# A change to a kernel

A Trainium2 kernel in raw Bass. Each change is traced through the code before it is run; then its result is given, and at the end why.

## The inputs

From the reference program:

~~~python
kernel_name = 'mk_lm_tower_d1_tok_ids768_r4_114790'
~~~

The reference program's inputs, by name, type and shape:

~~~text
x: int32 [4, 512]
L0_tok_tables: float32 [8, 4096, 24]
L0_tok_ln_scale: float32 [192]
L0_tok_ln_bias: float32 [192]
L0_attn_qkv_w: float32 [576, 192]
L0_attn_qkv_b: float32 [576]
L0_attn_proj_w: float32 [192, 192]
L0_attn_proj_b: float32 [192]
L0_ffn_gate_w: float32 [8, 192]
L0_ffn_w1: float32 [8, 192, 768]
L0_ffn_b1: float32 [8, 768]
L0_ffn_w2: float32 [8, 768, 192]
L0_ffn_b2: float32 [8, 192]
~~~

## The kernel

This version passes the check below. Parts that the changes do not touch are left out, as marked.

~~~python
from collections import Counter
from contextlib import ExitStack
import concourse.bass as bass
from concourse import mybir
F32 = mybir.dt.float32
BF16 = mybir.dt.bfloat16
I32 = mybir.dt.int32
U32 = mybir.dt.uint32
ALU = mybir.AluOpType
ACT = mybir.ActivationFunctionType
AX_X = mybir.AxisListType.X
P = 128
B, N, C = 4, 512, 192
NH, D = 12, 16
BUCKETS = 4096
CT = N // P
TILES = B * CT
KC, KW = 2, 96
GH = 4
GB = NH // GH
NG = B * GB
GC = GH * D
Q_PARTS, K_PARTS = "HMHMHL", "HHMMLH"
Q_ORDER, K_ORDER = (0, 2, 4, 1, 3, 5), (0, 1, 5, 2, 3, 4)
SD = len(Q_PARTS) * D
SLOTS = (4, 2)
UG = 2 * GH
VW = D + 1
E, HID = 8, 768
HC = HID // P
TOPK = 2
NBLK = (B * N * TOPK) // P + E - 1
DUMP = B * N
QSCALE = D ** -0.5
SIM_SCALE = 10.0
RING = 6
PRING = 12
XRING = 4
AHEAD = 8
LOOP_END = 32
W1W = HID + HID // 2
HB = HC // 2
OFF_C, OFF_E = 11, 54
PROJ = ("q_proj", "k_proj", "c_proj")
NORM = ("stats", "moments", "rstd")
IN_NORMS = [("embed_norm", x) for x in (*NORM, "centre", "affine")] + [("attn_stats", x) for x in NORM]
def schedule():
    ev = []
    def at(t, rank, kind, *args):
        ev.append((t, rank, kind, args))
    for b in range(B):
        a = GB * UG * b
        first, last = b == 0, b == B - 1
        for i, (norm, part) in enumerate(IN_NORMS):
            at({0: -9, 1: -3 + i / 10}.get(b, a - 40 + i * 1.25), 1, norm, b, part)
        at(-8 if first else a - 21, 0, "attn_norm", b)
        for j in range(2):
            h = j / 2
            at(-7 + h if first else a - 16.5 + h, 0, "x_transpose", b, j)
            at(-4 + h if first else a - 11 + j, 0, "v_proj", b, j)
        for i, kind in enumerate(PROJ):
            at(-6 + i if first else a - 15 + 1.25 * i, 0, kind, b)
            at(-5.7 + i if first else a - 14 + 1.25 * i, 1, "mid", kind, b)
        d = a + GB * UG - UG + OFF_C + UG + 4.25
        f = a + GB * UG - UG + OFF_E + UG + 5
        for j in range(2):
            h = j / 2
            at(d + h, 6, "o_transpose", b, 0, j)
            at(d + 1.5 + 2 * h, 6, "proj_norm", b, j)
            at(d + (3.5 if last else 8) + h, 6, "t_transpose", b, j)
            at(d + (4 if last else 8.75) + h, 6, "mid", "t_transpose", b, j)
            at(f + h, 6, "o_transpose", b, 1, j)
            at(f + 2.25 + h, 6, "proj_out", b, j)
            at(f + 9 + h, 6, "gate_transpose", b, j)
        at(d + 2.6 if last else d + 2.8, 6, "unit_tokens", b, "squares")
        at(f + 3, 6, "out_norm", b, "stats")
        at(f + 3.5, 6, "out_norm", b, "moments")
        at(d + 2.7 if last else d + 3.2, 6, "unit_tokens", b, "rstd")
        at(f + 4, 6, "out_norm", b, "rstd")
        at(d + 2.8 if last else d + 5, 6, "unit_tokens", b, "scale")
        at(f + 5.3, 6, "out_norm", b, "apply")
        at(f + 12, 6, "gate_logits", b)
    for g in range(NG):
        a = UG * g
        b = g // GB
        ready = GB * UG * b + GB * UG - UG + OFF_C + UG + 4.5 + (4.6 if b == B - 1 else 8.4)
        for r in range(len(Q_PARTS)):
            if g == 0:
                at(-4.7 if r < 3 else -3.2, 1, "load_qk", g, r)
            else:
                at(-3 + g if g < GB else a - (12.5 if g % GB else 8) + r / 2, 1, "load_qk", g, r)
            at(max(ready, a + OFF_E - 8) + r / 2, 7, "load_sim", g, r)
        for q in range(UG):
            for j in range(2):
                at(a + q + j / 2, 2, "max_unit", g, q, j)
                at(a + OFF_C + q + j / 2 - 0.25, 3, "exp_unit", g, q, j)
                at(a + OFF_E + q + j / 2, 4, "sim_unit", g, q, j)
            at(a + OFF_E + q + 1.25, 0, "mask", g, q)
        at(a + UG + 0.25, 5, "max_row", g)
        for c in range(CT):
            at(a + OFF_C + 4 + 2 * c, 5, "pv", g, c, 0)
            at(a + OFF_E + 4 + 2 * c, 5, "pv", g, c, 1)
        at(a + OFF_C + UG + 2, 1, "save", g, 0)
        at(a + OFF_E + UG + 2.75, 1, "save", g, 1)
        at(a + OFF_C + UG + 3.25, 5, "normalise", g, 0)
        at(a + OFF_E + UG + 4, 5, "normalise", g, 1)
    ev.sort(key=lambda e: (e[0], e[1]))
    return [(kind, args) for _, _, kind, args in ev]
PLACE = {
    ('embed_norm', 'stats'): (
        0, 10, 60, 179),
    ('embed_norm', 'moments'): (
        1, 16, 65, 207),
    ('embed_norm', 'rstd'): (
        2, 27, 72, 231),
    ('embed_norm', 'centre'): (
        3, 34, 82, 233),
    ('load_qk',): (
        4, 5, 6, 12, 15, 17, 19, 20, 21, 22, 23, 25, 28, 29, 30, 31, 32, 42, 104, 111, 112, 113, 120, 123, 124, 132,
        136, 137, 143, 158, 174, 181, 185, 186, 189, 194, 246, 251, 265, 271, 274, 280, 287, 292, 293, 297, 302, 304,
        342, 348, 351, 352, 356, 362, 429, 483, 491, 497, 505, 511, 522, 523, 527, 538, 546, 560, 616, 617, 623, 631,
        639, 640),
    ('embed_norm', 'affine'): (
        7, 37, 91, 245),
    ('attn_stats', 'stats'): (
        8, 38, 96, 260),
    ('attn_stats', 'moments'): (
        9, 41, 108, 266),
    ('attn_stats', 'rstd'): (
        11, 44, 148, 272),
    ('attn_norm',): (
        13, 45, 175, 344),
    ('x_transpose',): (
        14, 18, 53, 64, 205, 212, 377, 384),
    ('q_proj',): (
        24, 67, 218, 399),
    ('mid', 'q_proj'): (
        26, 74, 224, 418),
    ('k_proj',): (
        33, 71, 222, 412),
    ('c_proj',): (
        35, 80, 234, 416),
    ('mid', 'k_proj'): (
        36, 78, 226, 421),
    ('v_proj',): (
        39, 43, 84, 92, 242, 249, 504, 514),
    ('mid', 'c_proj'): (
        40, 89, 241, 434),
    ('max_unit',): (
        46, 47, 48, 49, 50, 51, 52, 54, 55, 56, 57, 58, 59, 61, 62, 63, 66, 68, 69, 73, 75, 76, 77, 79, 81, 86, 87,
        90, 94, 97, 99, 101, 105, 107, 110, 116, 119, 122, 127, 128, 131, 134, 139, 140, 145, 146, 150, 152, 155, 157,
        161, 162, 167, 168, 171, 173, 178, 180, 184, 188, 193, 197, 199, 201, 203, 208, 209, 210, 217, 220, 223, 227,
        230, 232, 239, 240, 247, 252, 254, 257, 259, 263, 269, 273, 278, 282, 286, 289, 291, 296, 299, 301, 308, 310,
        313, 318, 320, 322, 327, 331, 335, 338, 339, 346, 350, 354, 357, 358, 363, 367, 372, 376, 383, 387, 392, 395,
        402, 406, 409, 415, 422, 426, 432, 433, 442, 445, 451, 454, 462, 466, 471, 476, 482, 488, 495, 500, 509, 516,
        521, 528, 534, 537, 545, 550, 557, 563, 573, 577, 582, 586, 589, 594, 599, 601, 608, 612, 621, 626, 633, 637,
        645, 648, 655, 658, 663, 666, 672, 675, 678, 680, 693, 694, 707, 708, 714, 717, 725, 729, 737, 744, 749, 753,
        759, 764, 770, 773, 780, 784, 789, 791, 798, 804),
    ('max_row',): (
        70, 115, 164, 216, 268, 326, 393, 486, 572, 656, 736, 820),
    ('exp_unit',): (
        83, 85, 88, 93, 95, 98, 100, 103, 106, 109, 114, 118, 121, 125, 126, 130, 133, 135, 138, 144, 147, 149, 151,
        154, 156, 160, 163, 166, 169, 170, 172, 177, 182, 183, 187, 192, 195, 196, 200, 204, 206, 213, 214, 215, 219,
        221, 225, 229, 235, 237, 238, 244, 248, 253, 255, 258, 262, 267, 275, 276, 279, 284, 288, 290, 295, 300, 303,
        307, 309, 311, 315, 319, 321, 325, 330, 334, 337, 343, 345, 349, 353, 355, 359, 364, 366, 371, 375, 379, 390,
        398, 400, 401, 405, 411, 414, 423, 425, 431, 436, 441, 444, 450, 453, 461, 465, 470, 477, 481, 487, 494, 499,
        512, 515, 520, 526, 533, 542, 544, 549, 555, 562, 568, 576, 581, 585, 592, 593, 597, 600, 606, 611, 619, 625,
        632, 635, 644, 647, 653, 654, 662, 664, 671, 674, 679, 685, 690, 692, 700, 705, 713, 716, 723, 732, 735, 743,
        746, 752, 758, 761, 769, 772, 778, 781, 786, 794, 797, 803, 808, 812, 814, 817, 828, 831, 833, 837, 841, 845,
        850, 853, 858, 862, 867, 868, 873, 875, 880, 886, 887, 891, 893, 898, 901),
    ('pv', 0): (
        102, 117, 129, 141, 153, 165, 176, 190, 202, 211, 228, 236, 256, 270, 285, 305, 317, 332, 347, 361, 378, 396,
        417, 437, 455, 489, 503, 529, 551, 578, 595, 614, 641, 659, 676, 697, 720, 739, 760, 785, 790, 827, 838, 854,
        870, 884, 897, 911),
    ('save', 0): (
# ... lines 176 to 239 left out
def group(kind, args):
    if kind == "pv":
        return kind, args[2]
    if kind in ("save", "normalise", "o_transpose"):
        return kind, args[1]
    if kind == "mid":
        return kind, args[0]
    return (kind, *(a for a in args[1:] if isinstance(a, str)))
def order():
    ev = [None] * sum(len(places) for places in PLACE.values())
    seen = Counter()
    for kind, args in schedule():
        name = group(kind, args)
        ev[PLACE[name][seen[name]]] = (kind, args)
        seen[name] += 1
    return ev
EVENTS = order()
PSUM_KINDS = ("x_transpose", *PROJ, "v_proj", "max_unit", "max_row", "exp_unit", "normalise",
              "o_transpose", "proj_norm", "t_transpose", "sim_unit", "proj_out", "gate_transpose", "gate_logits")
UNIT = {ev: k for k, ev in enumerate(e for e in EVENTS if e[0] in PSUM_KINDS)}
SPLIT = {ev: k for k, ev in enumerate(e for e in EVENTS if e[0] in (*PROJ, "t_transpose"))}
def unit(kind, *args):
    return UNIT[(kind, args)]
def build(nc, ids, table, ln_scale, ln_bias, qkv_wt, qkv_b, proj_wt, proj_b, proj_wt_n, proj_b_n, gate_wt, w1, b1, w2, b2, out):
    ctx = ExitStack()
    with ctx:
        def sb(name, shape, dt=F32):
            return ctx.enter_context(nc.sbuf_tensor(name, shape, dt))
        def sem(name):
            return ctx.enter_context(nc.semaphore(name))
        x2_rows = nc.dram_tensor("x2_rows", (B * N, 2 * P), F32).ap()
        ident = sb("ident", [P, P])
        ids_sb = sb("ids_sb", [P, TILES], I32)
        rows_sb = sb("rows_sb", [P, TILES], I32)
        H = sb("H", [P, TILES, C])
        X = sb("X", [P, CT, C])
# ... lines 276 to 290 left out
        LG = sb("LG", [P, TILES, E])
# ... lines 292 to 294 left out
        def carve(arena, pos, free):
            v = arena[:, pos[0]:pos[0] + free]
            pos[0] += free
            return v
        P1 = carve(arena1, at1, PRING * N).rearrange("p (s n) -> p s n", s=PRING)
        XT = carve(arena1, at1, KC * N).rearrange("p (k n) -> p k n", k=KC)
        WQKV = carve(arena1, at1, KC * 3 * C).rearrange("p (k m) -> p k m", k=KC)
        PART = N // 2
        arena3 = sb("arena3", [P, 15 * PART + 2 * KC * N])
        PARTS = {nm: arena3[:, i * PART:(i + 1) * PART].bitcast(BF16)
                 for i, nm in enumerate(r + part for r in ("q", "k", "c", "t0", "t1") for part in "HML")}
        RESTS = 2 * KC
        REST = [arena3[:, 15 * PART + i * N:15 * PART + (i + 1) * N] for i in range(RESTS)]
        late_stacks = [sb(f"late_stacks{i}", [P, GH * N], BF16)[:, :] for i in range(SLOTS[0] + 1)]
        QS = [[carve(arena1, at1, GH * N // 2)[0:SD + 2].bitcast(BF16).rearrange("p (h n) -> p h n", h=GH) if i < 3
               else late_stacks[4][0:SD + 2].rearrange("p (h n) -> p h n", h=GH) for i in range(SLOTS[0])],
              [sb(f"QS1_{i}", [SD, GH, N], BF16)[:, :, :] for i in range(SLOTS[1])]]
        KS = [[late_stacks[i][0:SD + 2].rearrange("p (h n) -> p h n", h=GH) for i in range(SLOTS[0])],
# ... lines 313 to 318 left out
        V = [carve(arena2, at2, CT * NH * VW).rearrange("p (c h w) -> p c h w", c=CT, h=NH) for _ in range(B)]
        P2 = carve(arena2, at2, PRING * N).rearrange("p (s n) -> p s n", s=PRING)
        ACCS = carve(arena2, at2, 2 * N).rearrange("p (s n) -> p s n", s=2)
        O = [sb(f"O{ps}", [P, CT, C]) for ps in range(2)]
        OT = sb("OT", [P, KC, N])
        b1_sb = sb("b1_sb", [P, E, HC])
        xg_sb = sb("xg_sb", [P, XRING, 2 * P])
        T = sb("T", [P, CT, C])
        SQ = sb("SQ", [P, CT, C])
        PW = sb("PW", [KW + 1, KC, C])
        PWN = sb("PWN", [KW + 1, KC, C])
        GT = sb("GT", [KW, KC, E])
        MX = sb("MX", [P, 2, 4 * GH])
        MRH = sb("MRH", [4 * GH, 2, P], BF16)
        MRM = sb("MRM", [4 * GH, 2, P], BF16)
# ... lines 334 to 363 left out
        NQ = TOPK * TILES
        HQ = NQ // 2
# ... lines 366 to 383 left out
        HT = [v.rearrange("p (k t) -> p k t", k=HC) for v in (*(carve(arena3, at3, HID) for _ in range(2)),
# ... lines 385 to 387 left out
        XG = [xg_sb[:, i, :] for i in range(XRING)]
        XGT = [OT[:, :, i * P:(i + 1) * P] for i in range(2)]
        Y = [T[:, 2 + i, :] for i in range(2)]
        psum = ctx.enter_context(nc.psum_tensor("psum", [P, 8, N], F32))
        acc = [psum[:, 6, :], psum[:, 7, :]]
        def slot(k):
            return psum[:, k % RING, :]
        by_expert = psum[:, 6, 0:E * (TILES + 1)].rearrange("p (e t) -> p e t", e=E)
        def slot_tiles(k):
            return psum[:, k % RING, 0:2 * C].rearrange("p (c d) -> p c d", c=2)
        hid_ps = [[psum[:, 2 * i + hc // HB, hc % HB * P:(hc % HB + 1) * P] for hc in range(HC)] for i in range(2)]
        xgt_ps = [psum[:, 4 + i, 0:KC * P].rearrange("p (k t) -> p k t", k=KC) for i in range(2)]
        y_ps = [psum[:, 6 + i, 0:C] for i in range(2)]
        ids_in, lnw_in, wqkv_in, pw_in, gt_in = (sem(s) for s in ("ids_in", "lnw_in", "wqkv_in", "pw_in", "gt_in"))
        ident_set, consts_set, ones_set, stack_ones_set, rows_ready = (
            sem(x) for x in ("ident_set", "consts_set", "ones_set", "stack_ones_set", "rows_ready"))
        gathered = [sem(f"gathered0_{c}") for c in range(CT)] + [sem(f"gathered{b}") for b in range(1, B)]
        filled = [sem(f"psum_filled{s}") for s in range(RING)]
        freed = [sem(f"psum_freed{s}") for s in range(RING)]
        hi_written, mid_written, lo_written, row_hi = (sem(x) for x in ("hi_written", "mid_written", "lo_written", "row_hi"))
        x_ready = sem("x_ready")
# ... lines 409 to 434 left out
        def wait_filled(e, k):
            e.wait_ge(filled[k % RING], k // RING + 1)
        def wait_consumed(e, k):
            e.wait_ge(freed[k % RING], k // RING + 1)
        def split_of(kind, args):
            return f"t{args[1]}" if kind == "t_transpose" else kind[0]
        def split_source(role, g):
            kind = "t_transpose" if role == "T" else "c_proj" if g % GB == 2 else f"{role.lower()}_proj"
            return kind, ((g // GB, 1 if g % GB == 2 else 0) if role == "T" else (g // GB,))
        def part_rows(role, part, g):
            source = split_source(role, g)
            half = g % GB if g % GB < 2 else int(role != "Q")
            return PARTS[split_of(*source) + part][GC * half:GC * half + GC, :]
        LOADS = 16 * len(Q_PARTS)
        def lo_part(eng, kind, *args):
            n = SPLIT[(kind, args)]
            part = split_of(kind, args)
            eng.wait_ge(mid_written, n + 1)
            eng.tensor_tensor(PARTS[part + "L"], REST[n % RESTS], PARTS[part + "M"], ALU.subtract).then_inc(lo_written, 1)
        def load_part(eng, g, r, ps, dst, role, parts, done):
            n = SPLIT[split_source(role, g)]
            eng.wait_ge({"H": hi_written, "M": mid_written, "L": lo_written}[parts[r]], n + 1)
            last_reader = ("exp_unit", "sim_unit")[ps]
            if g >= SLOTS[ps]:
                wait_filled(eng, unit(last_reader, g - SLOTS[ps], UG - 1, 1))
            eng.dma_start(dst[g % SLOTS[ps]][r * D:(r + 1) * D, :, :].rearrange("d h n -> d (h n)"),
                          part_rows(role, parts[r], g)).then_inc(done[g % SLOTS[ps]], 16)
        def wait_past(e, s_, v):
            if not isinstance(v, int) or v > 0:
                e.wait_ge(s_, v)
        def over_pairs(eng, step):
            for j in range(0, XRING, 2):
                step(j, j)
            with eng.Fori(1, LOOP_END // XRING) as turn_no:
                for r in range(0, XRING, 2):
                    step(XRING * turn_no + r, r)
            for j in range(LOOP_END, NBLK, 2):
                step(j, j % XRING)
        def pair(j):
            return [j + h for h in range(2) if not isinstance(j, int) or j + h < NBLK]
        with nc.Block() as block:
            @block.sync
            def _(sp):
                sp.dma_start(ids_sb[:, :].rearrange("p (b c) -> p b c", b=B),
                             ids.rearrange("b (p c) -> p b c", c=CT)).then_inc(ids_in, 16)
                sp.dma_start(scale_b[:, :], ln_scale.partition_broadcast(P)).then_inc(lnw_in, 16)
                sp.dma_start(bias_b[:, :], ln_bias.partition_broadcast(P)).then_inc(lnw_in, 16)
                sp.dma_start(WQKV[0:KW], qkv_wt.rearrange("(k p) m -> p k m", k=KC)).then_inc(wqkv_in, 16)
                sp.dma_start(WQKV[KW:KW + 1, 0, :], qkv_b.unsqueeze(0)).then_inc(wqkv_in, 16)
                sp.dma_start(PW[0:KW], proj_wt.rearrange("(k p) m -> p k m", k=KC)).then_inc(pw_in, 16)
                sp.dma_start(PW[KW:KW + 1, 0, :], proj_b.unsqueeze(0)).then_inc(pw_in, 16)
                sp.dma_start(PWN[0:KW], proj_wt_n.rearrange("(k p) m -> p k m", k=KC)).then_inc(pw_in, 16)
                sp.dma_start(PWN[KW:KW + 1, 0, :], proj_b_n.unsqueeze(0)).then_inc(pw_in, 16)
                sp.dma_start(b1_sb[:, :, :], b1).then_inc(b1_in, 16)
                sp.dma_start(GT[:, :, :], gate_wt.rearrange("(k p) e -> p k e", k=KC)).then_inc(gt_in, 16)
                for kind, args in EVENTS:
                    if kind == "load_qk":
                        g, r = args
                        load_part(sp, g, Q_ORDER[r], 0, QS[0], "Q", Q_PARTS, qk_loaded["q"])
                    elif kind == "max_row":
                        g, = args
                        wait_consumed(sp, unit("max_row", g))
                        for r, m in enumerate((MRH, MRM)):
                            sp.dma_start(QS[0][g % SLOTS[0]][SD + r:SD + r + 1, :, :].rearrange("o h n -> o (h n)"),
                                         m[:, g % 2, :]).then_inc(row_loaded[g % SLOTS[0]], 16)
                    elif kind == "load_sim":
                        g, r = args
                        load_part(sp, g, Q_ORDER[r], 1, QS[1], "T", Q_PARTS, sim_loaded["q"])
                        if args == (NG - 1, len(Q_PARTS) - 1):
                            sp.wait_ge(pv_done[0], CT * NG)
                            for e in range(E):
                                sp.dma_start(w1_sb[:, e, 0:HID], w1[e, 0:P, :]).then_inc(w1_in, 16)
                            for h in range(2):
                                sp.dma_start(w1_sb[h * P // 2:(h + 1) * P // 2, :, HID:W1W],
                                             w1[:, P:C, h * HID // 2:(h + 1) * HID // 2].rearrange("e p h -> p e h")).then_inc(w1_in, 16)
                            sp.wait_ge(zeros_set, 1)
                            for i in range(2):
                                sp.dma_start(out[DUMP + i * P:DUMP + (i + 1) * P, :], zeros[:, :]).then_inc(dump_in, 16)
                    elif kind == "normalise" and args == (NG - 1, 1):
                        wait_filled(sp, unit("normalise", NG - 1, 1))
                        sp.wait_ge(pv_done[0], CT * NG)
                        for e in range(E):
                            sp.dma_start(w2_sb[:, e], w2[e].rearrange("(k p) d -> p k d", p=P)).then_inc(w2_in, 16)
                    elif kind == "out_norm" and args[1] == "apply":
                        b = args[0]
                        sp.wait_ge(x2_ready, b + 1)
                        rows, tiles = x2_rows.rearrange("(p t) d -> p t d", t=TILES), slice(CT * b, CT * (b + 1))
                        sp.dma_start(rows[:, tiles, 0:C], X2[:, :, :]).then_inc(x2_stored, 16)
                        sp.dma_start(rows[:, tiles, C:2 * P], X2[:, :, P:C]).then_inc(x2_stored, 16)
                        sp.dma_start(out[0:B * N, :].rearrange("(p t) d -> p t d", t=TILES)[:, tiles, :],
                                     H[:, tiles, :]).then_inc(h_stored, 16)
                sp.wait_ge(lists_ready, 1)
                sp.dma_start(b2_b, b2.partition_broadcast(P)).then_inc(b2_in, 16)
                for i in range(2):
                    sp.wait_ge(scattered[i], 16 * ((NBLK + 1 - i) // 2))
            @block.gpsimd
            def _(pool):
                pool.memset(ident[:, :], 0.0).then_inc(pool_step, 1)
                pool.wait_ge(pool_step, 1)
                pool.affine_select(out=ident[:, :], in_=ident[:, :], compare_op=ALU.not_equal, fill=1.0, base=0,
                                   pattern=[[-1, P]], channel_multiplier=1).then_inc(ident_set, 1)
                pool.wait_ge(rows_ready, 1)
                def look_up(b):
                    for t in range(CT * b, CT * (b + 1)):
                        pool.indirect_dma_start(H[:, t, :], None, table,
                                                bass.IndirectOffsetOnAxis(ap=rows_sb[:, t:t + 1], axis=0)
                                                ).then_inc(gathered[t] if b == 0 else gathered[CT + b - 1], 16)
# ... lines 542 to 578 left out
                def gather(j):
                    if j >= XRING:
                        pool.wait_ge(xgt_filled, j - XRING + 1)
                    pool.indirect_dma_start(XG[j % XRING], None, x2_rows,
                                            bass.IndirectOffsetOnAxis(ap=slot_token[:, j:j + 1], axis=0)
                                            ).then_inc(xg_loaded[j % XRING], 16)
# ... lines 585 to 600 left out
            def _(act):
                logs = [0]
                def inverse_root(dst, log, src, eps):
                    act.activation(log, src, ACT.Ln, bias=eps).then_inc(log_done, 1)
                    logs[0] += 1
                    act.wait_ge(log_done, logs[0])
                    return act.activation(dst, log, ACT.Exp, scale=-0.5)
                act.preload_act_table_set("natural_log_exp_and_others")
                act.wait_ge(eps_set, 1)
                for kind, args in EVENTS:
# ... lines 611 to 638 left out
                    k = unit(kind, *args)
                    done = freed[k % RING]
                    s = slot(k)
                    if kind == "x_transpose":
                        b, j = args
# ... lines 644 to 702 left out
                def step(j0, r0):
                    for h, j in enumerate(pair(j0)):
                        e = act.value_load(blk_expert[0:1, bass.ds(j, 1)], min_val=0, max_val=E - 1)
                        act.wait_ge(hid_filled, j + 1)
                        wait_past(act, y_filled, j - XRING + 1)
                        for hc in range(HC):
                            last = act.activation(HT[r0 + h][:, hc, :], hid_ps[h][hc], ACT.Gelu,
                                                  bias=b1_sb[:, bass.ds(e, 1), hc:hc + 1].rearrange("p o h -> p (o h)"))
                        last.then_inc(hid_done, 1)
# ... lines 712 to 715 left out
            def _(dve):
                steps = [0]
                def link(ins):
                    steps[0] += 1
                    ins.then_inc(dve_step, 1)
                    dve.wait_ge(dve_step, steps[0])
                chain_at = {}
                def chain(name, ins):
                    steps[0] += 1
                    chain_at[name] = steps[0]
                    ins.then_inc(dve_step, 1)
                def norm_part(name, part, mean_var, src, done, fetched=None):
                    if part == "stats":
                        for c in range(CT):
                            if fetched is not None:
                                dve.wait_ge(fetched[c], 16)
                            last = dve.bn_stats(stats[name][:, c, :], src[:, c, :])
                        chain(name, last)
                    elif part == "moments":
                        dve.wait_ge(dve_step, chain_at[name])
                        for c in range(CT):
                            last = dve.bn_aggr(mean_var[:, c, :], stats[name][:, c, :])
                        last.then_inc(done, 1)
                def refine(root, term, x, add):
                    link(dve.scalar_tensor_tensor(term, root, -0.5, root, ALU.mult, ALU.mult))
                    link(dve.scalar_tensor_tensor(term, x, add, term, ALU.add, ALU.mult))
                    link(dve.scalar_tensor_tensor(root, term, 1.5, root, ALU.add, ALU.mult))
                def norm_apply(dst, src, mean_var, rstd):
                    for c in range(src.shape[1]):
                        last = dve.tensor_scalar(dst[:, c, :], src[:, c, :], mean_var[:, c, 0:1], rstd[:, c:c + 1],
                                                 ALU.subtract, ALU.mult)
                    return last
# ... lines 748 to 753 left out
                for kind, args in EVENTS:
# ... lines 755 to 803 left out
                    elif kind in (*PROJ, "t_transpose"):
                        n = SPLIT[(kind, args)]
                        dve.wait_ge(hi_written, n + 1)
                        if n >= RESTS:
                            dve.wait_ge(lo_written, n - RESTS + 1)
                        dve.tensor_tensor(REST[n % RESTS], slot(k), PARTS[split_of(kind, args) + "H"], ALU.subtract).then_inc(freed[k % RING], 1)
                    elif kind == "max_unit":
                        g, q, j = args
# ... lines 812 to 814 left out
                        wait_filled(dve, k)
                        dve.tensor_reduce(MX[:, g % 2, CT * i + c:CT * i + c + 1], slot(k), AX_X, ALU.max
                                          ).then_inc(freed[k % RING], 1)
                    elif kind == "max_row":
                        g, = args
                        dve.wait_ge(row_hi, g + 1)
                        dve.scalar_tensor_tensor(MRM[:, g % 2, :], slot(k)[0:4 * GH, 0:P], -1.0,
                                                 MRH[:, g % 2, :], ALU.mult, ALU.subtract
                                                 ).then_inc(freed[k % RING], 1)
                    elif kind == "mask":
                        g, q = args
# ... lines 826 to 830 left out
                    elif kind == "normalise":
                        g, ps = args
                        wait_filled(dve, k)
                        v = slot(k).rearrange("p (c h w) -> p c h w", c=CT, h=GH)
                        link(dve.reciprocal(rec[:, :, :], v[:, :, :, D]))
                        if g % GB == 0:
# ... lines 837 to 839 left out
                        dve.tensor_tensor(o, v[:, :, :, 0:D], rec[:, :, :].unsqueeze(3).to_broadcast([P, CT, GH, D]),
                                          ALU.mult).then_inc(freed[k % RING], 1)
                    elif kind == "unit_tokens":
                        b, part = args
# ... lines 844 to 856 left out
                    elif kind == "proj_out":
                        b, j = args
                        h = H[:, CT * b + 2 * j:CT * b + 2 * j + 2, :]
                        wait_filled(dve, k)
                        dve.tensor_tensor(h, slot_tiles(k), h, ALU.add).then_inc(freed[k % RING], 1)
                    elif kind == "out_norm":
                        b, part = args
# ... lines 864 to 876 left out
                    elif kind == "gate_logits":
                        b, = args
                        wait_filled(dve, k)
                        dve.tensor_copy(LG[:, CT * b:CT * (b + 1), :],
                                        slot(k)[:, 0:CT * E].rearrange("p (c e) -> p c e", e=E)).then_inc(freed[k % RING], 1)
                def per_expert(v):
                    return v.unsqueeze(2).to_broadcast([P, TILES, E])
                a, bb, rest = (rt[nm][:, :, :] for nm in ("a", "b", "rest"))
                m, p0, p1, total = (col[nm][:, :] for nm in ("m", "p0", "p1", "s"))
                oh = [top_oh[:, n, :, :] for n in range(TOPK)]
                dve.wait_ge(acc_saved[0], NG)
                dve.memset(by_expert[:, :, 0], 0.0).then_inc(prefix_zeroed, 1)
                dve.wait_ge(iotas_set, 1)
                wait_consumed(dve, unit("gate_logits", B - 1))
                link(dve.tensor_reduce(m, LG[:, :, :], AX_X, ALU.max))
                dve.tensor_tensor(a, LG[:, :, :], per_expert(m), ALU.subtract).then_inc(shifted, 1)
                dve.wait_ge(exped, 1)
                link(dve.scalar_tensor_tensor(a, bb, 1.0, expert_rank[:, :, :], ALU.is_ge, ALU.mult))
                link(dve.tensor_reduce(m, a, AX_X, ALU.min))
                link(dve.tensor_tensor(oh[0], a, per_expert(m), ALU.is_equal))
                link(dve.scalar_tensor_tensor(rest, oh[0], -4.0, bb, ALU.mult, ALU.add))
                link(dve.tensor_reduce(p1, rest, AX_X, ALU.max))
                link(dve.tensor_tensor(a, rest, per_expert(p1), ALU.is_equal))
                link(dve.tensor_tensor(a, a, expert_rank[:, :, :], ALU.mult))
                link(dve.tensor_reduce(m, a, AX_X, ALU.min))
                link(dve.tensor_tensor(oh[1], a, per_expert(m), ALU.is_equal))
                dve.tensor_tensor(chose[:, :, :].rearrange("p e t -> p t e"), oh[0], oh[1], ALU.add).then_inc(chosen, 1)
                link(dve.tensor_reduce(total, bb, AX_X, ALU.add))
                link(dve.reciprocal(p0, total))
                link(dve.tensor_tensor(p1, p1, p0, ALU.mult))
                dve.wait_ge(counted, 1)
                by_tile = prefix[:, :, 0:TILES]
                link(dve.tensor_tensor_scan(prefix[:, :, :].rearrange("p e t -> p (e t)"), not_first[:, :, :].rearrange("p e t -> p (e t)"),
                                            psum[:, 6, 0:E * (TILES + 1)], 0.0, ALU.mult, ALU.add))
                cnt, end, base = (exp8[nm][:, :] for nm in ("n", "end", "base"))
                link(dve.tensor_scalar(exp8_i[:, :], prefix[:, :, TILES], float(P - 1), None, ALU.add))
                link(dve.tensor_scalar(exp8_i[:, :], exp8_i[:, :], P.bit_length() - 1, None, ALU.arith_shift_right))
                link(dve.tensor_copy(cnt, exp8_i[:, :]))
                link(dve.tensor_tensor_scan(end, ones[:, 0:E], cnt, 0.0, ALU.mult, ALU.add))
                link(dve.tensor_tensor(base, end, cnt, ALU.subtract))
                link(dve.scalar_tensor_tensor(by_tile, base.unsqueeze(2).to_broadcast([P, E, TILES]), float(P), by_tile, ALU.mult, ALU.add))
                link(dve.tensor_tensor(a, psum[:, 0, 0:P].rearrange("p (e t) -> p t e", e=E), by_tile.rearrange("p e t -> p t e"), ALU.add))
                link(dve.tensor_tensor(placed[:, :, :, :], top_oh[:, :, :, :], a.unsqueeze(1).to_broadcast([P, TOPK, TILES, E]), ALU.mult))
                link(dve.tensor_reduce(place[:, :, :], placed[:, :, :, :], AX_X, ALU.add))
                link(dve.tensor_copy(place_i[:, :, :], place[:, :, :]))
                link(dve.tensor_scalar(part_i[:, :, :], place_i[:, :, :], P.bit_length() - 1, None, ALU.arith_shift_right))
                link(dve.tensor_copy(blk_b[:, :, :], part_i[:, :, :]))
                blk = blk_b[:, :, :].rearrange("p n t -> p (n t)")
                dve.tensor_tensor(oh_blk, block_no_b[:, :].unsqueeze(1).to_broadcast([P, NQ, NBLK]),
                                  blk.unsqueeze(2).to_broadcast([P, NQ, NBLK]), ALU.is_equal).then_inc(blocks_marked, 1)
                dve.wait_ge(blocks_marked, 1)
                for n in range(TOPK):
                    dve.tensor_tensor(tag[:, n * TILES:(n + 1) * TILES, 1, :], oh_blk[:, n * TILES:(n + 1) * TILES, :],
                                      tile_no[:, :].unsqueeze(2).to_broadcast([P, TILES, NBLK]), ALU.mult).then_inc(tags_ready, 1)
                link(dve.tensor_scalar(part_i[:, :, :], place_i[:, :, :], P - 1, None, ALU.bitwise_and))
                link(dve.tensor_copy(row_f[:, :, :], part_i[:, :, :]))
                rows = row_f[:, :, :].rearrange("p n t -> p (n t)")
                for q in range(NQ):
                    dve.tensor_scalar(oh_row[q // HQ][:, q % HQ, :], slot_no[:, :], rows[:, q:q + 1], None, ALU.is_equal).then_inc(row_ready, 1)
                dve.wait_ge(listed, 1)
                tok = slot_tmp
                link(dve.tensor_copy(slot_weight[:, :], psum[:, 2, NBLK:2 * NBLK]))
                link(dve.tensor_tensor(tok, psum[:, 2, 0:NBLK], slot_weight[:, :], ALU.add))
                dve.tensor_scalar(slot_token[:, :], tok, -1.0, 0.0, ALU.add, ALU.max).then_inc(tokens_ready, 1)
                for i in range(2):
                    odd = slice(i, NBLK, 2)
                    last = dve.tensor_scalar(slot_dump[:, odd], tok[:, odd], 0.0, dump_1[:, i:i + 1], ALU.is_equal, ALU.mult)
                link(last)
                dve.scalar_tensor_tensor(slot_dest[:, :], tok, -1.0, slot_dump, ALU.add, ALU.add)
                link(dve.tensor_tensor(blk_ge, block_no[0:1, :].unsqueeze(2).to_broadcast([1, NBLK, E]),
                                       end[0:1, :].unsqueeze(1).to_broadcast([1, NBLK, E]), ALU.is_ge))
                link(dve.tensor_reduce(blk_expert_f[:, :], blk_ge, AX_X, ALU.add))
                link(dve.tensor_tensor(changes, blk_expert_f[:, 1:NBLK], blk_expert_f[:, 0:NBLK - 1], ALU.not_equal))
                dve.scalar_tensor_tensor(scatter_after[:, 1:NBLK], changes, 16.0,
                                         landed_two[:, :, :].rearrange("o a b -> o (a b)")[:, 0:NBLK - 1], ALU.mult, ALU.add)
                dve.tensor_scalar(blk_expert[:, :], blk_expert_f[:, :], float(E - 1), None, ALU.min).then_inc(lists_ready, 1)
                dve.wait_ge(lists_ready, 1)
                def split_weights():
                    link(dve.scalar_tensor_tensor(m, p0, 1e-9, p1, ALU.add, ALU.add))
                    link(dve.reciprocal(m, m))
                    dve.tensor_tensor(weight[:, 0, :], p0, m, ALU.mult)
                    link(dve.tensor_tensor(weight[:, 1, :], p1, m, ALU.mult))
                    w = weight[:, :, :].rearrange("p n t -> p (n t)")
                    link(dve.tensor_copy(weight_part[0][:, :], w))
                    link(dve.tensor_tensor(weight_rest[:, :], w, weight_part[0][:, :], ALU.subtract))
                    link(dve.tensor_copy(weight_part[1][:, :], weight_rest[:, :]))
                    link(dve.tensor_tensor(weight_part[2][:, :], weight_rest[:, :], weight_part[1][:, :], ALU.subtract))
                def weigh_slots(h):
                    for i in range(3):
                        dve.tensor_tensor(wtag[h][:, :, i, :], oh_blk[:, h * HQ:(h + 1) * HQ, :],
                                          weight_part[i][:, h * HQ:(h + 1) * HQ].unsqueeze(2).to_broadcast([P, HQ, NBLK]),
                                          ALU.mult).then_inc(wtags_ready, 1)
                def gather_weights():
                    dve.wait_ge(weights_listed, 1)
                    parts = psum[:, 7, 0:3 * NBLK]
                    link(dve.tensor_copy(slot_weight[:, :], parts[:, 2 * NBLK:3 * NBLK]))
                    link(dve.tensor_tensor(slot_weight[:, :], parts[:, NBLK:2 * NBLK], slot_weight[:, :], ALU.add))
                    dve.tensor_tensor(slot_weight[:, :], parts[:, 0:NBLK], slot_weight[:, :], ALU.add).then_inc(weights_ready, 1)
                    dve.wait_ge(weights_ready, 1)
                def stage(j, i):
                    e = dve.value_load(blk_expert[0:1, bass.ds(j, 1)], min_val=0, max_val=E - 1)
                    wait_past(dve, hid_filled, j - 1)
                    dve.tensor_copy(W1S[i], w1_sb[:, bass.ds(e, 1), :].rearrange("p o h -> p (o h)")).then_inc(w1_staged, 1)
                def take_tokens(j, i):
                    dve.wait_ge(xgt_filled, j + 1)
                    dve.tensor_copy(XGT[i], xgt_ps[i]).then_inc(xgt_ready, 1)
                def weigh_output(j0, j, i):
                    e = dve.value_load(blk_expert[0:1, bass.ds(j, 1)], min_val=0, max_val=E - 1)
                    dve.wait_ge(y_filled, j + 1)
                    wait_past(dve, scattered[i], 8 * j0)
                    dve.tensor_tensor(Y[i], y_ps[i], b2_b[:, bass.ds(e, 1), :].rearrange("p o d -> p (o d)"), ALU.add).then_inc(y_biased, 1)
                    dve.wait_ge(y_biased, j + 1)
                    if not isinstance(j, int) or j >= 3:
                        landed = dve.value_load(scatter_after[0:1, bass.ds(j, 1)], min_val=16, max_val=16 * NBLK)
                        dve.wait_ge(scattered[1 - i], landed)
                    elif j >= 1:
                        dve.wait_ge(scattered[1 - i], 16 * ((j + 1) // 2))
                    dve.tensor_scalar(Y[i], Y[i], slot_weight[:, bass.ds(j, 1)], None, ALU.mult).then_inc(y_weighted, 1)
                def step(j0, r0):
                    later = pair(j0 + 4)
                    for i, j in enumerate(later):
                        stage(j, i)
                    for i, j in enumerate(later):
                        take_tokens(j, i)
                    if isinstance(j0, int) and j0 == 0:
                        gather_weights()
                    for i, j in enumerate(pair(j0)):
                        weigh_output(j0, j, i)
                dve.wait_ge(w1_in, 16 * (E + 2))
                stage(0, 0)
                take_tokens(0, 0)
                stage(1, 1)
                split_weights()
                take_tokens(1, 1)
                stage(2, 0)
                weigh_slots(0)
                stage(3, 1)
                take_tokens(2, 0)
                take_tokens(3, 1)
                weigh_slots(1)
                dve.wait_ge(b2_in, 16)
                over_pairs(dve, step)
            @block.tensor
            def _(pe):
                pe.wait_ge(ident_set, 1)
                for kind, args in EVENTS:
                    if kind == "pv":
                        if args == (0, 0, 0):
                            pe.wait_ge(ones_set, 1)
                        g, c, ps = args
                        b = g // GB
                        if ps == 0:
                            for q in (2 * c, 2 * c + 1):
                                for j in range(2):
                                    wait_consumed(pe, unit("exp_unit", g, q, j))
                            wait_consumed(pe, unit("v_proj", b, c // 2))
                        else:
                            pe.wait_ge(masked, UG * g + 2 * (c + 1))
                        if c == 0 and g >= 1:
                            pe.wait_ge(acc_saved[ps], g)
                        for i in range(GH):
                            n = 2 * UG * g + GH * c + i
                            last = pe.matmul(acc[ps][32 * i:32 * i + VW, :], V[b][:, c, GH * (g % GB) + i, :],
                                             (P1, P2)[ps][:, n % PRING, :], start=c == 0, stop=c == CT - 1)
                        last.then_inc(pv_done[ps], 1)
                        continue
                    if kind not in PSUM_KINDS:
                        continue
                    k = unit(kind, *args)
                    s = slot(k)
                    if k >= RING:
                        wait_consumed(pe, k - RING)
                    if kind in ("x_transpose", "t_transpose", "o_transpose", "gate_transpose"):
                        b, kc = args[0], args[-1]
                        src = O[args[1]] if kind == "o_transpose" else {"x_transpose": X, "t_transpose": T, "gate_transpose": X2}[kind]
                        if kind == "x_transpose":
                            pe.wait_ge(x_ready, b + 1)
                        elif kind == "gate_transpose":
                            pe.wait_ge(x2_ready, b + 1)
                        elif kind == "t_transpose":
                            pe.wait_ge(t_ready, b + 1)
                        else:
                            for g in range(GB * b, GB * b + GB):
                                wait_consumed(pe, unit("normalise", g, args[1]))
                        width, stride = (2 * GC, GC) if kind == "t_transpose" else (KW, KW)
                        for c in range(CT):
                            last = pe.transpose(s[0:width, c * P:(c + 1) * P], src[:, c, kc * stride:kc * stride + width],
                                                ident[:, :])
                    elif kind in PROJ:
                        b, = args
                        m0 = 2 * GC * PROJ.index(kind)
                        for kc in range(KC):
                            wait_consumed(pe, unit("x_transpose", b, kc))
                        if b == 0:
                            pe.wait_ge(wqkv_in, 32)
                            pe.wait_ge(consts_set, 1)
                        for kc in range(KC):
                            rows = KW + (kc == 0)
                            last = pe.matmul(s, WQKV[0:rows, kc, m0:m0 + 2 * GC], XT[0:rows, kc, :], start=kc == 0, stop=kc == KC - 1)
                    elif kind == "v_proj":
                        b, j = args
                        for kc in range(KC):
                            wait_consumed(pe, unit("x_transpose", b, kc))
                        for c in range(2):
                            for kc in range(KC):
                                rows = KW + (kc == 0)
                                last = pe.matmul(slot_tiles(k)[:, c, :], XT[0:rows, kc, (2 * j + c) * P:(2 * j + c + 1) * P],
                                                 WQKV[0:rows, kc, 2 * C:3 * C], start=kc == 0, stop=kc == KC - 1)
                    elif kind == "max_unit":
                        g, q, j = args
                        i, c, sl = (2 * q + j) % GH, q // 2, g % SLOTS[0]
                        if (q, j) == (0, 0):
                            for side in "qk":
                                pe.wait_ge(qk_loaded[side][sl], LOADS * (g // SLOTS[0] + 1))
                        last = pe.matmul(s, QS[0][sl][0:SD, i, c * P:(c + 1) * P], KS[0][sl][0:SD, i, :], start=True, stop=True)
                    elif kind == "exp_unit":
                        g, q, j = args
                        i, c, sl = (2 * q + j) % GH, q // 2, g % SLOTS[0]
                        if (g, q, j) == (0, 0, 0):
                            pe.wait_ge(stack_ones_set, SLOTS[0])
                        if (q, j) == (0, 0):
                            pe.wait_ge(row_loaded[sl], 32 * (g // SLOTS[0] + 1))
                        last = pe.matmul(s, KS[0][sl][:, i, c * P:(c + 1) * P], QS[0][sl][:, i, :], start=True, stop=True)
                    elif kind == "sim_unit":
                        g, q, j = args
                        i, c, sl = (2 * q + j) % GH, q // 2, g % SLOTS[1]
                        if (q, j) == (0, 0):
                            for side in "qk":
                                pe.wait_ge(sim_loaded[side][sl], LOADS * (g // SLOTS[1] + 1))
                        last = pe.matmul(s, QS[1][sl][:, i, c * P:(c + 1) * P], KS[1][sl][:, i, :], start=True, stop=True)
                    elif kind == "max_row":
                        g, = args
                        for q in range(UG - 2, UG):
                            for j in range(2):
                                wait_consumed(pe, unit("max_unit", g, q, j))
                        last = pe.transpose(s[0:4 * GH, 0:P], MX[:, g % 2, :], ident[:, :])
                    elif kind == "normalise":
                        g, ps = args
                        pe.wait_ge(acc_saved[ps], g + 1)
                        for c in range(CT):
                            last = pe.transpose(s[:, c * P:(c + 1) * P], ACCS[:, ps, c * P:(c + 1) * P], ident[:, :])
                    elif kind in ("proj_norm", "proj_out"):
                        b, j = args
                        norm = kind == "proj_norm"
                        for kc in range(KC):
                            wait_consumed(pe, unit("o_transpose", b, int(not norm), kc))
                        if b == 0:
                            pe.wait_ge(pw_in, 64)
                        for c in range(2):
                            for kc in range(KC):
                                rows = KW + (kc == 0)
                                last = pe.matmul(slot_tiles(k)[:, c, :], OT[0:rows, kc, (2 * j + c) * P:(2 * j + c + 1) * P],
                                                 (PWN if norm else PW)[0:rows, kc, :], start=kc == 0, stop=kc == KC - 1)
                    elif kind == "gate_logits":
                        b, = args
                        for kc in range(KC):
                            wait_consumed(pe, unit("gate_transpose", b, kc))
                        if b == 0:
                            pe.wait_ge(gt_in, 16)
                        for c in range(CT):
                            for kc in range(KC):
                                last = pe.matmul(s[:, c * E:(c + 1) * E], OT[0:KW, kc, c * P:(c + 1) * P], GT[:, kc, :],
                                                 start=kc == 0, stop=kc == KC - 1)
                    last.then_inc(filled[k % RING], 1)
                pe.wait_ge(iotas_set, 1)
                pe.wait_ge(prefix_zeroed, 1)
                pe.wait_ge(chosen, 1)
                pe.matmul(by_expert[:, :, 1:TILES + 1], ones_b[:, :], chose[:, :, :], start=True, stop=True)
                pe.matmul(psum[:, 0, 0:P].rearrange("p (e t) -> p e t", e=E), before_b[:, :], chose[:, :, :], start=True, stop=True).then_inc(counted, 1)
                pe.wait_ge(tags_ready, 3)
                for q in range(NQ):
                    pe.wait_ge(row_ready, q + 1)
                    last = pe.matmul(psum[:, 2, 0:2 * NBLK], oh_row[q // HQ][:, q % HQ, :], tag[:, q, :, :].rearrange("p s j -> p (s j)"),
                                     start=q == 0, stop=q == NQ - 1)
                last.then_inc(listed, 1)
                def turn(j, r):
                    i = r % 2
                    pe.wait_ge(xg_loaded[r], 16 // XRING * (j + XRING - r))
                    wait_past(pe, xgt_ready, j - 1)
                    pe.transpose(xgt_ps[i][:, 0, :], XG[r][:, 0:P], ident[:, :])
                    pe.transpose(xgt_ps[i][:, 1, :], XG[r][:, P:2 * P], ident[:, :]).then_inc(xgt_filled, 1)
                def first_wide(j, i):
                    pe.wait_ge(xgt_ready, j + 1)
                    pe.wait_ge(w1_staged, j + 1)
                    wait_past(pe, hid_done, j - 1)
                    for hc in range(HC):
                        pe.matmul(hid_ps[i][hc], W1S[i][:, hc * P:(hc + 1) * P], XGT[i][:, 0, :],
                                  start=hc % HB == 0, stop=False, skip_group_check=True)
                def first_narrow(j, i):
                    for m in range(HB):
                        for h in range(2):
                            half = slice(h * P // 2, (h + 1) * P // 2)
                            last = pe.matmul(hid_ps[i][HB * h + m], W1S[i][half, HID + m * P:HID + (m + 1) * P],
                                             XGT[i][half, 1, :], start=False, stop=True, skip_group_check=True)
                    last.then_inc(hid_filled, 1)
                def second_layer(j, i, r):
                    e = pe.value_load(blk_expert[0:1, bass.ds(j, 1)], min_val=0, max_val=E - 1)
                    pe.wait_ge(hid_done, j + 1)
                    wait_past(pe, y_weighted, j - 1)
                    if isinstance(j, int) and j == 1:
                        pe.wait_ge(weights_ready, 1)
                    for hc in range(HC):
                        last = pe.matmul(y_ps[i], HT[r][:, hc, :], w2_sb[:, bass.ds(e, 1), hc, :].rearrange("p o d -> p (o d)"),
                                         start=hc == 0, stop=hc == HC - 1)
                    last.then_inc(y_filled, 1)
                def list_weights():
                    for q in range(NQ):
                        if q % HQ == 0:
                            pe.wait_ge(wtags_ready, 3 * (q // HQ + 1))
                        last = pe.matmul(psum[:, 7, 0:3 * NBLK], oh_row[q // HQ][:, q % HQ, :],
                                         wtag[q // HQ][:, q % HQ, :, :].rearrange("p s j -> p (s j)"), start=q == 0, stop=q == NQ - 1)
                    last.then_inc(weights_listed, 1)
                def step(j0, r0):
                    later = pair(j0 + 2)
                    for i, j in enumerate(later):
                        first_wide(j, i)
                    for i, j in enumerate(later):
                        first_narrow(j, i)
                    if isinstance(j0, int) and j0 == 0:
                        list_weights()
                    for h, j in enumerate(pair(j0 + 4)):
                        turn(j, r0 + h)
                    for h, j in enumerate(pair(j0)):
                        second_layer(j, h, r0 + h)
                pe.wait_ge(lists_ready, 1)
                turn(0, 0)
                first_wide(0, 0)
                first_narrow(0, 0)
                turn(1, 1)
                first_wide(1, 1)
                first_narrow(1, 1)
                turn(2, 2)
                turn(3, 3)
                pe.wait_ge(w2_in, 16 * E)
                over_pairs(pe, step)
def kernel(x, L0_tok_tables, L0_tok_ln_scale, L0_tok_ln_bias, L0_attn_qkv_w, L0_attn_qkv_b, L0_attn_proj_w,
           L0_attn_proj_b, L0_ffn_gate_w, L0_ffn_w1, L0_ffn_b1, L0_ffn_w2, L0_ffn_b2):
    import numpy as np
    import concourse.bacc as bacc
    from concourse.bass_utils import run_bass_kernel_spmd
    primes = (31, 43, 59, 61, 73, 97, 103, 113)
    r = np.arange(BUCKETS)
    tables = np.asarray(L0_tok_tables)
    table = np.concatenate([tables[h][(r + 1) * p % BUCKETS] for h, p in enumerate(primes)], axis=1)
    by_width = np.arange(C).reshape(GB, GH, D).transpose(0, 2, 1).reshape(-1)
    whole, rest = by_width[:2 * GC], by_width[2 * GC:]
    qkv_cols = np.concatenate([whole, C + whole, rest, C + rest, 2 * C + np.arange(C)])
# ... lines 1224 to 1233 left out
    args = [nc.dram_tensor(k, a.shape, mybir.dt.from_np(a.dtype), kind="ExternalInput").ap() for k, a in arrays.items()]
    result = nc.dram_tensor("result", (B * N + 2 * P, C), F32, kind="ExternalOutput").ap()
# ... lines 1236 to 1239 left out
~~~

## The check

Each version is built for the chip and then run in the instruction-level simulator with its race detector on. The run must end, and the outputs must be finite and agree with the reference within bounds. A version can fail by a data race, a semaphore race, a deadlock, NaN or inf, wrong values, a read of memory that it has not written, or a refusal by the build. The simulator fills memory that was never written with NaN and refuses most reads of bytes that still belong to an earlier tile.

## Change 1, to the kernel above

~~~diff
--- before.py
+++ after.py
@@ -37,6 +37,8 @@
 PRING = 12
 XRING = 4
 AHEAD = 8
+HEAD_TURNS = 135
+LOAD_TURNS = 45
 LOOP_END = 32
 W1W = HID + HID // 2
 HB = HC // 2
@@ -1018,7 +1020,11 @@
                 over_pairs(dve, step)
             @block.tensor
             def _(pe):
+                def keep_clock(n):
+                    for _ in range(n):
+                        pe.transpose(psum[:, RING - 1, 0:P], ident[:, :], ident[:, :])
                 pe.wait_ge(ident_set, 1)
+                keep_clock(HEAD_TURNS)
                 for kind, args in EVENTS:
                     if kind == "pv":
                         if args == (0, 0, 0):
@@ -1085,6 +1091,8 @@
                     elif kind == "max_unit":
                         g, q, j = args
                         i, c, sl = (2 * q + j) % GH, q // 2, g % SLOTS[0]
+                        if (g, q, j) == (0, 0, 0):
+                            keep_clock(LOAD_TURNS)
                         if (q, j) == (0, 0):
                             for side in "qk":
                                 pe.wait_ge(qk_loaded[side][sl], LOADS * (g // SLOTS[0] + 1))
~~~

### Trace

1. The hunks, in the diff's order.
- Constants: `HEAD_TURNS = 135` and `LOAD_TURNS = 45` are new Python integers and touch no memory.
- PE prologue: `keep_clock(n)` issues n transposes of `ident` into `psum[:, RING - 1, 0:P]`, which is bank 5, columns 0 to 127. It has no wait and no increment. `keep_clock(HEAD_TURNS)` runs after `pe.wait_ge(ident_set, 1)`.
- `max_unit`: for (0, 0, 0) only, `keep_clock(LOAD_TURNS)` runs before the `qk_loaded` waits.

2. Operand legality. `ident` is `sb("ident", [P, P])`, F32, used as both input and identity. The output is a [128, 128] F32 slice of 512 bytes inside one 2 KiB bank. The existing `pe.transpose(xgt_ps[i][:, 0, :], XG[r][:, 0:P], ident[:, :])` has the same operand kinds. PE writes PSUM, its one output path. No space is added.

3. Who writes `ident` before the first read? Pool runs the memset, then `affine_select(...).then_inc(ident_set, 1)`. PE waits `ident_set >= 1` before both new calls. That closes the source side, and nothing printed rewrites `ident` afterwards.

4. Head call: does another engine use bank 5 while the 135 transposes run? Bank 5 is `slot(k)` for k = 5, 11, 17 and so on. A consumer of unit 5 waits for `filled[5] >= 1`, which comes from `last.then_inc(filled[k % RING], 1)` on PE after these transposes. The Trainium skill's PSUM page says matmuls start and complete in program order, so that increment follows all 135. They raise no semaphore themselves, so no count shifts. The bits they leave set do not matter to unit 5, whose column groups open with `start=kc == 0`. This call closes.

5. Load call: what does bank 5 hold then? The unit numbers come from `PLACE`, taking PSUM kinds below position 46.
- `x_transpose` at 14 and 18: units 0 and 1.
- `q_proj` at 24: unit 2.
- `k_proj` at 33: unit 3.
- `c_proj` at 35: unit 4.
- `v_proj` at 39 and 43: units 5 and 6.
- `max_unit` (0, 0, 0) at 46: unit 7, whose own bank is 1.
The `mid` events at 26, 36 and 40 are not in `PSUM_KINDS`. So bank 5 holds unit 5, `v_proj` (0, 0), written by `slot_tiles(k)[:, c, :]` into columns 0:384. The new writes cover columns 0:128 of that result.

6. Has PE waited for the reader of unit 5? Follow every PE wait up to the call.
- Units 0 to 5 have k < RING, so they make no ring wait. The `x_transpose` units wait for `x_ready`, the projections and `v_proj` wait for `x_transpose` units 0 and 1 to be consumed, and the projections also wait for `wqkv_in` and `consts_set`.
- Unit 6 runs `wait_consumed(pe, 0)`.
- Unit 7 runs `wait_consumed(pe, 1)`, which is `freed[1] >= 1`.
None names `freed[5]`. The first ring wait on it is `wait_consumed(pe, k - RING)` at k = 11, four units later.

7. Could the `qk_loaded` waits supply the order? They are printed after the inserted call, so the transposes do not sit behind them. Between unit 5's last matmul and the transposes PE has only the four matmuls of unit 6 and the `freed[0]` and `freed[1]` waits. Those frees concern `x_transpose` units and say nothing of unit 5.

8. Could the consumer be ordered otherwise? The branch that drains `v_proj` is left out, but it must run on another engine, since PE cannot read PSUM, and it cannot read the result before `filled[5] >= 1`. Its release is the `freed[5]` increment that unit 11 awaits. Hence PE's 45 writes and the read of `slot_tiles(5)` are unordered in both directions. The Trainium skill also makes a PE write against another engine's access to one bank and quadrant a collision.

9. Middle and last trips: the condition fires once, so later groups add nothing. If the transposes land first, the first 128 columns of that V projection become identity data, and wrong values would follow; that depends on timing, while the missing order holds on every schedule.

10. Weighing: the head call is ordered, and the operands and `ident` are sound. The load call overwrites live bank 5 without waiting for unit 5 to be freed. The forecast is a data race in PSUM bank 5, met before any comparison of values.

Verdict before the run: it fails with a data race (chance of passing: 4 in 100).

### Result

The version failed with a data race.

~~~text
PsumBankConflict: PSUM bank conflict (core 0): Activation READ(psum) and the earlier PE WRITE(psum) both use PSUM bank 5, partitions 0-31, and nothing orders them: the earlier instruction is PE instruction #168 and engine Activation is only synchronized with PE instructions through #153.
Prior Instruction I-6252 :  PE Matmult out=[dt.float32@psum_set+2560:[[4096, 128], [1, 128]]] in=[dt.float32@ident_set:[[128, 128], [1, 128]], dt.float32@ident_set:[[128, 128], [1, 128]]] start_tensor_calc=True stop_tensor_calc=True is_transpose=True tile_size=(128, 128) tile_position=(0, 0) 
Current Instruction I-1395 : ACT Activation wait:S[psum_filled5]>=1 out=[dt.float32@arena2_set:[[10432, 128], [17, 24], [1, 16]]] in=[dt.float32@psum_set+2560:[[4096, 128], [1, 384]], 0, 1, 0] func=ActivationFunctionType.Copy  update:S[psum_freed5]++1
~~~

## Trying a fix

Step 8 found it: Activation reads unit 5 in bank 5, columns 0:384, while PE #168 is a `LOAD_TURNS` transpose and Activation is synchronized only through #153. The repair must target a bank PE already owns there: unit 7's `s`, bank 1, after `freed[1] >= 1`.

~~~diff
--- before.py
+++ after.py
@@ -1021,9 +1021,9 @@
             @block.tensor
             def _(pe):
-                def keep_clock(n):
+                def keep_clock(n, dst):
                     for _ in range(n):
-                        pe.transpose(psum[:, RING - 1, 0:P], ident[:, :], ident[:, :])
+                        pe.transpose(dst[:, 0:P], ident[:, :], ident[:, :])
                 pe.wait_ge(ident_set, 1)
-                keep_clock(HEAD_TURNS)
+                keep_clock(HEAD_TURNS, slot(RING - 1))
                 for kind, args in EVENTS:
                     if kind == "pv":
@@ -1093,5 +1093,5 @@
                         i, c, sl = (2 * q + j) % GH, q // 2, g % SLOTS[0]
                         if (g, q, j) == (0, 0, 0):
-                            keep_clock(LOAD_TURNS)
+                            keep_clock(LOAD_TURNS, s)
                         if (q, j) == (0, 0):
                             for side in "qk":
~~~

The 45 transposes now follow `wait_consumed(pe, 1)` and precede unit 7's matmul, which overwrites all of `s` with `start=True` before raising `filled[1]` to 2. Its reader therefore comes after both. The head call still uses bank 5 before unit 5 exists. No wait, count or space is added, and both call sites pass the new argument. The remaining risk is a second fault in left-out lines that the stop concealed, which seems small. Chance of passing: 95 in 100.

The patched version passed the check.

The run confirms that the load call in unit 7's own bank is ordered under the check; the patched version was not run on a chip. The patch cures the fault, keeps both sets of transposes and adds no wait. The cause's "must target a bank PE already owns" is too strong: a wait for `freed[5] >= 1` before the load call would order bank 5 too.

## Why change 1 failed

The deciding rule comes from the Trainium skill's PSUM page: a TensorE write and a ScalarE read in one bank and quadrant at once collide. Before the change, PE next wrote bank 5 at unit 11, behind `wait_consumed(pe, k - RING)`. A chip is exposed to that error, and to V columns overwritten before they are copied; not run.

The trace in hindsight. Step 6 decided it, and it holds. Step 5's unit numbers recount correctly, since the printed `PLACE` entries fill every position from 0 to 45. Step 8 rested on the left-out branch that drains `v_proj`; the message settles which engine reads and that it raises `psum_freed5`. Step 4's closing of the head call is borne out by the patched version, which leaves those 135 transposes in bank 5 and passes.

To carry over. When filler PE work is added that writes a PSUM ring bank, check which unit occupies that bank at that place in the event order, and whether PE has already waited for that unit's `freed` increment.
